# A change to a kernel

A Trainium2 kernel in Tile. Each change is traced through the code before it is run; then its result is given, and at the end why.

## The kernel

This version passes the check below.

~~~python
from collections import defaultdict
from contextlib import ExitStack
from functools import partial
from types import SimpleNamespace
import concourse.bass as bass
import concourse.tile as tile
from concourse import mybir
from concourse._compat import with_exitstack
F32 = mybir.dt.float32
AF = mybir.ActivationFunctionType
ALU = mybir.AluOpType
AX = mybir.AxisListType
PSUM = bass.MemoryType.PSUM
DRAM = bass.MemoryType.DRAM
P = 128
T = 512
DG = 32
SQ = 4
NP = 16
CC = 8
KEEP = 4
LAG = 7
EPS = 1e-5
@with_exitstack
def kernel_body(ctx: ExitStack, tc: tile.TileContext, a: dict, out: bass.AP):
    nc = tc.nc
    x = a["x"]
    B, C, H, W = x.shape
    L = H * W
    NCH = L // T
    DI = a["mlp_w1T"].shape[1]
    NH = DI // P
    NS = (a["x_wT"].shape[1] - a["dt_wT"].shape[0]) // 2
    NG = NS // SQ
    ND = P // DG
    R = a["dt_wT"].shape[0]
    NX = R + 2 * NS
    KC = a["conv_wT"].shape[0]
    HALO = KC - 1
    WF = W // 2 + 1
    NF = a["wg_wT"].shape[1]
    cpool = ctx.enter_context(tc.tile_pool(name="const", bufs=1))
    dpool = ctx.enter_context(tc.tile_pool(name="dram", bufs=1, space=DRAM))
    spool = ctx.enter_context(tc.tile_pool(name="stats", bufs=2))
    opool = ctx.enter_context(tc.tile_pool(name="outs", bufs=2, space=DRAM))
    def const(name, shape, src):
        t = cpool.tile(shape, F32, tag=name, name=name)
        nc.sync.dma_start(out=t, in_=src)
        return t
    def col(name):
        n = a[name].shape[0] // P
        return const(name, [P, n], a[name].rearrange("(j p) -> p j", p=P))
    def first_constants(s):
        s.b1 = col("mlp_b1")
        s.w2 = const("w2", [P, NH, C], a["mlp_w2T"].rearrange("(j p) c -> p j c", p=P))
        s.b2 = col("mlp_b2")
        win = s.win = const("win", [P, 2 * DI], a["in_wT"])
        wck = s.wck = const("wck", [P, KC, DI], a["conv_wT"].partition_broadcast(P))
        s.cb = col("conv_b")
        s.wx = const("wx", [P, NH, NX], a["x_wT"].rearrange("(j p) r -> p j r", p=P))
        s.wdt = const("wdt", [R, DI], a["dt_wT"])
        s.bdt = col("dt_b")
        s.ident = const("ident", [P, P], a["c_ident"])
        alog = const("alog", [P, NH * NG * ND], a["alog_q"])
        dvec = col("D")
        s.sel = const("sel", [P, DG], a["c_sel"])
        for t in range(KC):
            nc.vector.tensor_mul(wck[:, t, :], win[:, 0:DI], wck[:, t, :])
        amat = s.amat = cpool.tile([P, NH * NG * ND], F32, tag="amat", name="amat")
        nc.scalar.activation(amat, alog, AF.Exp)
        nc.vector.tensor_scalar_mul(amat, amat, -1.0)
        s.diag = cpool.tile([P, NH, P], F32, tag="diag", name="diag")
        for j in range(NH):
            nc.vector.tensor_scalar_mul(s.diag[:, j, :], s.ident, dvec[:, j : j + 1])
    def later_constants(s):
        s.wo = const("wo", [P, NH, C], a["out_wT"].rearrange("(j p) c -> p j c", p=P))
        s.gnw = col("gn_w")
        s.gnb = col("gn_b")
        s.g0 = const("g0", [P, P], a["c_g0"])
        s.g1 = const("g1", [P, P], a["c_g1"])
        s.gam = col("gn_gamma")
        s.bet = col("gn_beta")
        s.wagg = const("wagg", [P, 2, C], a["agg_wT"].rearrange("(j p) o -> p j o", p=P))
        s.bagg = col("agg_b")
        s.wwg = const("wwg", [P, NF], a["wg_wT"])
        s.bwg = const("bwg", [P, NF], a["wg_b"].partition_broadcast(P))
        s.resw = const("resw", [P, 1], a["residual_weight"].partition_broadcast(P))
        s.eps = cpool.tile([P, 1], F32, tag="eps", name="eps")
        nc.vector.memset(s.eps, EPS)
        s.ones = cpool.tile([P, P], F32, tag="ones", name="ones")
        nc.vector.memset(s.ones, 1.0)
    def later_products(s, psum):
        weff0 = s.weff0 = cpool.tile([P, C], F32, tag="weff0", name="weff0")
        nc.vector.tensor_scalar_mul(weff0, s.wagg[:, 0, :], s.gam[:, 0:1])
        nc.vector.scalar_tensor_tensor(weff0, s.wagg[:, 1, :], s.gam[:, 1:2], weff0, ALU.mult, ALU.add)
        s.bias0 = cpool.tile([P, 1], F32, tag="bias0", name="bias0")
        pb0 = psum("bias0")
        for j in range(2):
            nc.tensor.matmul(pb0[:, 0:1], s.wagg[:, j, :], s.bet[:, j : j + 1], start=j == 0, stop=j == 1)
        nc.vector.tensor_add(s.bias0, pb0[:, 0:1], s.bagg)
    w1 = const("w1", [P, DI], a["mlp_w1T"])
    wts = [cpool.tile([P, NF], F32, tag=f"wts{b}", name=f"wts{b}") for b in range(B)]
    x1 = [dpool.tile([C, H, W], F32, tag=f"x1_{b}", name=f"x1_{b}") for b in range(B)]
    x1flat = [t.rearrange("c h w -> c (h w)") for t in x1]
    xflat = x.rearrange("b c h w -> b c (h w)")
    stats, outs = {}, {}
    shared = SimpleNamespace(**{k: v for k, v in locals().items() if k not in ("ctx", "tc")})
    block0(tc, shared)
    block1(tc, shared)
def block0(tc, s):
    nc, B, NCH, NH, NS, NG, ND, R, NX, KC, HALO, C, L, NF, DI = (
        s.nc, s.B, s.NCH, s.NH, s.NS, s.NG, s.ND, s.R, s.NX, s.KC, s.HALO, s.C, s.L, s.NF, s.DI,
    )
    NT = T // P
    with ExitStack() as ctx:
        def pool(name, bufs, **kw):
            return ctx.enter_context(tc.tile_pool(name=name, bufs=bufs, **kw))
        p1 = pool("p1", 1)
        p2 = pool("p2", 2)
        hpool = pool("hb", 4)
        tiny = pool("tiny", 2)
        dbc = pool("dbc", 2, space=DRAM)
        psp = pool("psp", 2, space=PSUM)
        psy = pool("psy", 1, space=PSUM)
        pst = pool("pst", 1, space=PSUM)
        psd = pool("psd", 1, space=PSUM)
        def psum(n):
            return psp.tile([P, T], F32, tag="pp", name=f"pp_{n}")
        def turn_bank(n):
            return pst.tile([P, T], F32, tag="pt", name=f"pt_{n}")
        st = {}
        stats, outs = s.stats, s.outs
        def pre(k):
            b, i = divmod(k, NCH)
            d = st[k] = {}
            ps = {}
            def load():
                xt = d["xt"] = p1.tile([P, T], F32, tag="xt", name=f"xt_{k}")
                (nc.sync if k else nc.scalar).dma_start(out=xt, in_=s.xflat[b, :, i * T : (i + 1) * T])
            def h1_mm():
                for j in range(NH):
                    ps["h", j] = psum(f"h1_{k}_{j}")
                    nc.tensor.matmul(ps["h", j], s.w1[:, j * P : (j + 1) * P], d["xt"], start=True, stop=True)
            def h1_act():
                d["h1"] = p1.tile([P, NH, T], F32, tag="hd", name=f"h1_{k}")
                for j in range(NH):
                    nc.scalar.activation(d["h1"][:, j, :], ps["h", j], AF.Relu, bias=s.b1[:, j : j + 1])
            def xm_mm():
                ps["xm"] = psum(f"xm_{k}")
                for j in range(NH):
                    nc.tensor.matmul(ps["xm"], s.w2[:, j, :], d["h1"][:, j, :], start=j == 0, stop=j == NH - 1)
            def xm_act():
                xm = d["xm"] = p2.tile([P, HALO + T], F32, tag="xm", name=f"xm_{k}")
                if i == 0:
                    nc.vector.memset(xm[:, 0:HALO], 0.0)
                else:
                    nc.scalar.copy(xm[:, 0:HALO], st[k - 1]["xm"][:, T : T + HALO])
                nc.scalar.activation(xm[:, HALO:], ps["xm"], AF.Identity, bias=s.b2)
            def z_mm():
                for j in range(NH):
                    ps["z", j] = psum(f"z_{k}_{j}")
                    w = s.win[:, DI + j * P : DI + (j + 1) * P]
                    nc.tensor.matmul(ps["z", j], w, d["xm"][:, HALO:], start=True, stop=True)
            def z_act():
                d["zs"] = p2.tile([P, NH, T], F32, tag="zs", name=f"zs_{k}")
                for j in range(NH):
                    nc.scalar.copy(d["zs"][:, j, :], ps["z", j])
            def cv_mm(j):
                ps["cv", j] = psum(f"cv_{k}_{j}")
                for t in range(KC):
                    w = s.wck[:, t, j * P : (j + 1) * P]
                    nc.tensor.matmul(ps["cv", j], w, d["xm"][:, t : t + T], start=t == 0, stop=t == KC - 1)
            def silu_act():
                u = d["u"] = p2.tile([P, NH, T], F32, tag="u", name=f"u_{k}")
                for j in range(NH):
                    nc.scalar.activation(u[:, j, :], ps["cv", j], AF.Silu, bias=s.cb[:, j : j + 1])
            def z_silu():
                nc.scalar.activation(d["zs"], d["zs"], AF.Silu)
            def xd_mm():
                ps["xd"] = turn_bank(f"xd_{k}")
                for j in range(NH):
                    nc.tensor.matmul(
                        ps["xd"][0:NX, :], s.wx[:, j, :], d["u"][:, j, :], start=j == 0, stop=j == NH - 1
                    )
            def xd_act():
                xd = d["xd"] = p2.tile([NX, T], F32, tag="xd", name=f"xd_{k}")
                nc.scalar.copy(xd, ps["xd"][0:NX, :])
                bc = d["bc"] = dbc.tile([2, NS, T], F32, tag="bc", name=f"bc_{k}")
                nc.sync.dma_start(out=bc.rearrange("q s t -> (q s) t"), in_=xd[R:NX, :])
            def bc_load():
                for q, tag in enumerate("BC"):
                    t = d[tag] = p2.tile([P, NG - 1 + q, T], F32, tag=f"r{tag}", name=f"r{tag}_{k}")
                    rows = d["bc"][q, (1 - q) * SQ :, :].rearrange("(g s) t -> s g t", s=SQ)
                    for m in range(SQ):
                        nc.sync.dma_start(out=t[m * DG : (m + 1) * DG], in_=rows[m].partition_broadcast(DG))
            def dt_mm():
                for j in range(NH):
                    ps["dt", j] = psum(f"dt_{k}_{j}")
                    nc.tensor.matmul(
                        ps["dt", j], s.wdt[:, j * P : (j + 1) * P], d["xd"][0:R, :], start=True, stop=True
                    )
            def dt_act():
                delta = d["delta"] = p1.tile([P, NH, T], F32, tag="hd", name=f"delta_{k}")
                d["dd"] = dbc.tile([2, DI, T], F32, tag="dd", name=f"dd_{k}")
                for j in range(NH):
                    nc.scalar.activation(delta[:, j, :], ps["dt", j], AF.Softplus, bias=s.bdt[:, j : j + 1])
                for j in range(NH):
                    nc.sync.dma_start(out=d["dd"][0, j * P : (j + 1) * P, :], in_=delta[:, j, :])
            def xd_turn():
                ps["xt"] = turned(f"xdt_{k}")
                for t in range(NT):
                    nc.tensor.transpose(ps["xt"][:, t, 0:NX], d["xd"][:, t * P : (t + 1) * P], s.ident[0:NX, 0:NX])
            def xd_turn_act():
                d["xdt"] = p1.tile([P, NT, NX], F32, tag="xdt", name=f"xdt_{k}")
                nc.scalar.copy(d["xdt"], ps["xt"][:, :, 0:NX])
            def du_turn(h):
                ps["dut"] = turned(f"dut_{k}_{h}")
                for t in range(2):
                    for j in range(NH):
                        at = (2 * h + t) * P
                        nc.tensor.transpose(
                            ps["dut"][:, 2 * t + j, :], d["du"][:, j, at : at + P], s.ident
                        )
            def bt_act(h, n0, n1):
                if h == n0 == 0:
                    d["bt"] = p2.tile([P, NT, NH * ND, SQ, DG], F32, tag="bt", name=f"bt_{k}")
                for n in range(n0, n1):
                    t, q = divmod(n, SQ)
                    src = ps["dut"][:, 2 * t : 2 * t + 2, :].rearrange("p j (g d) -> p (j g) d", d=DG)
                    nc.scalar.activation(
                        d["bt"][:, 2 * h + t, :, q, :], src, AF.Copy, scale=d["xdt"][:, 2 * h + t, R + q : R + q + 1]
                    )
            def du_pool(j):
                if j == 0:
                    d["du"] = p1.tile([P, NH, T], F32, tag="du", name=f"du_{k}")
                du = d["du"][:, j, :]
                nc.gpsimd.tensor_tensor(du, d["delta"][:, j, :], d["u"][:, j, :], ALU.mult)
                nc.sync.dma_start(out=d["dd"][1, j * P : (j + 1) * P, :], in_=du)
            def rep_load(j):
                for q, tag in enumerate(("delta", "du")):
                    t = d[tag, j] = p2.tile([P, ND, T], F32, tag=f"r{tag}", name=f"r{tag}_{k}_{j}")
                    rows = d["dd"][q, j * P : (j + 1) * P, :].rearrange("(g d) t -> d g t", d=DG)
                    for m in range(SQ):
                        nc.sync.dma_start(out=t[m * DG : (m + 1) * DG], in_=rows)
            return [
                (-9, "pe", load), (-7, "pe", h1_mm), (-6, "act", h1_act), (-5, "pe", xm_mm), (-4, "act", xm_act),
                (0, "pe", partial(cv_mm, 0)), (1, "pe", partial(cv_mm, 1)), (2, "act", silu_act),
                (NP - 3, "pe", z_mm), (NP - 1, "act", z_act), (NP + 2, "act", z_silu), (3, "pe", xd_mm), (4, "act", xd_act), (5, "pe", dt_mm), (5, "pe", xd_turn),
                (5, "act", bc_load), (6, "act", dt_act), (7, "act", xd_turn_act), (7, "pool", partial(du_pool, 0)),
                (7, "pool", partial(du_pool, 1)), (8, "pe", partial(du_turn, 0)), (9, "act", partial(rep_load, 0)),
                (8, "pool", partial(bt_act, 0, 0, 1)), (9, "act", partial(bt_act, 0, 1, 5)),
                (10, "act", partial(bt_act, 0, 5, 8)), (11, "pe", partial(du_turn, 1)),
                (11, "pool", partial(bt_act, 1, 0, 1)), (12, "act", partial(bt_act, 1, 1, 2)),
                (13, "act", partial(bt_act, 1, 2, 5)), (14, "act", partial(bt_act, 1, 5, 8)),
                (16, "pe", partial(rep_load, 1)),
            ]
        def turned(n):
            return pst.tile([P, NT, P], F32, tag="pt", name=f"pt_{n}")
        def norming(k):
            return k >= NCH and 2 <= k % NCH < 2 + NCH // 2
        def place(r, p):
            return (p - r) % ND
        def by_vector(k, j, r, p):
            if norming(k):
                return p > 1 and (j, r, p) != (1, 2, 2)
            return p > 1 or (k % 2 == 1 and (j, r, p) == (1, 2, 1))
        def dbu(u):
            k, r = divmod(u, NH * NG)
            j, r = divmod(r, NG)
            d = st[k]
            hb = d["hb", j, r] = hpool.tile([P, ND, T], F32, tag="hb", name=f"hb_{k}_{j}_{r}")
            p = 1
            while p < NG:
                m = place(r, p)
                n = min(NG - p, ND - m)
                nc.gpsimd.tensor_tensor(
                    hb[:, p : p + n, :], d["du", j][:, m : m + n, :], d["B"][:, p - 1 : p - 1 + n, :], ALU.mult
                )
                p += n
        def pair(n):
            k, r = divmod(n, NP)
            u, p = divmod(r, ND // 2)
            j, r = divmod(u, NG)
            return k, j, r, 2 * p
        def dbu_turn(n):
            k, j, r, p = pair(n)
            d = st[k]
            if p == 0:
                b = d["b0"] = psd.tile([P, T], F32, tag="b0", name=f"b0_{k}_{j}_{r}")
                for t in range(NT):
                    src = d["bt"][:, t, j * ND + place(r, 0), :, :].rearrange("p s d -> p (s d)")
                    nc.tensor.transpose(b[:, t * P : (t + 1) * P], src, s.ident)
        def exps(n):
            k, j, r, p = pair(n)
            d = st[k]
            d["da", p] = [
                (psd if p + q else p2).tile([P, T], F32, tag=f"da{p + q}", name=f"da{p + q}_{k}_{j}_{r}")
                for q in range(2)
            ]
            for q in range(2):
                m = place(r, p + q)
                c = (j * NG + p + q) * ND + m
                nc.scalar.activation(d["da", p][q], d["delta", j][:, m, :], AF.Exp, scale=s.amat[:, c : c + 1])
        def scans(n):
            k, j, r, p = pair(n)
            d = st[k]
            hb = d["hb", j, r]
            das = d.pop(("da", p))
            dve = [q for q in range(2) if by_vector(k, j, r, p + q)]
            pool = [q for q in range(2) if q not in dve]
            last = d["last", j, r, p] = tiny.tile([P, 2], F32, tag=f"st{j}_{r}_{p}", name=f"st_{k}_{j}_{r}_{p}")
            if pool:
                h = p2.tile([P, 2, T], F32, tag="h", name=f"h_{k}_{j}_{r}_{p}", bufs=3)
            for q in range(2):
                b = hb[:, p + q, :] if p + q else d.pop("b0")
                init = 0.0 if k % NCH == 0 else st[k - 1]["last", j, r, p][:, q : q + 1]
                o = das[q] if q in dve else h[:, q, :]
                nc.vector.tensor_tensor_scan(o, das[q], b, init, ALU.mult, ALU.add)
            for q in dve:
                nc.vector.tensor_tensor(hb[:, p + q, :], das[q], d["C"][:, p + q, :], ALU.mult)
                nc.scalar.copy(last[:, q : q + 1], das[q][:, T - 1 : T])
            if pool:
                q = slice(pool[0], pool[-1] + 1)
                ps = slice(p + pool[0], p + pool[-1] + 1)
                nc.gpsimd.tensor_tensor(hb[:, ps, :], h[:, q, :], d["C"][:, ps, :], ALU.mult)
                todo[n + 1, "late"].append(partial(nc.scalar.copy, last[:, q], h[:, q, T - 1]))
        def sums(u):
            k, r = divmod(u, NH * NG)
            j, r = divmod(r, NG)
            d = st[k]
            if r == 0:
                y = d["y", j] = psy.tile([P, T], F32, tag="y", name=f"y_{k}_{j}")
                nc.tensor.matmul(y, s.diag[:, j, :], d["u"][:, j, :], start=True, stop=False)
            y = d["y", j]
            for p in range(ND):
                m = place(r, p)
                nc.tensor.matmul(
                    y[m * DG : (m + 1) * DG, :], s.sel, d["hb", j, r][:, p, :], start=False, stop=r == NG - 1
                )
        def post(k):
            b, i = divmod(k, NCH)
            d = st[k]
            def gate(j):
                nc.vector.tensor_mul(d["zs"][:, j, :], d["zs"][:, j, :], d["y", j])
            def o_mm():
                d["po"] = psum(f"o_{k}")
                for j in range(NH):
                    nc.tensor.matmul(d["po"], s.wo[:, j, :], d["zs"][:, j, :], start=j == 0, stop=j == NH - 1)
            def o_act():
                if i == 0:
                    stats[b] = s.spool.tile([P, NCH, 6], F32, tag="stats", name=f"stats_{b}")
                    outs[b] = s.opool.tile([C, L], F32, tag="ob", name=f"ob_{b}")
                d["o"] = p2.tile([P, T], F32, tag="o", name=f"o_{k}", bufs=3)
                nc.scalar.copy(d["o"], d["po"])
                nc.sync.dma_start(out=outs[b][:, i * T : (i + 1) * T], in_=d["o"])
            def o_stats():
                nc.vector.bn_stats(stats[b][:, i, :], d["o"])
                st.pop(k - 1, None)
            return [
                (26, "dve", partial(gate, 0)), (34, "dve", partial(gate, 1)), (36, "pe", o_mm), (37, "act", o_act),
                (50, "dve", o_stats),
            ]
        n_chunks = B * NCH
        todo = defaultdict(list)
        for k in range(n_chunks):
            for at, phase, f in pre(k) + post(k):
                todo[at + (k - 1) * NP, phase].append(f)
        todo[min(n for n, _ in todo), "end"].append(partial(s.first_constants, s))
        todo[4, "end"].append(partial(s.later_constants, s))
        todo[8, "end"].append(partial(s.later_products, s, psum))
        io = SimpleNamespace(big=p2, bufs=3, small=p1, psum=psum)
        def norm(i):
            c = (2 + i // 2) * NP
            return c - 3 + i % 2, c + 2, c + 3
        def agg(i):
            c = (2 + NCH // 2 + i // 2) * NP
            if c < NCH * NP:
                return c + 4, c + 7, c + 8, None
            c = i * NP
            return c + 9, c + 15, c + 15, turn_bank
        for b in range(B - 1):
            for at, phase, f in finish(s, io, b, NP + 7, norm, agg):
                todo[at + (b + 1) * NCH * NP, phase].append(f)
        for n in range(n_chunks * NP):
            todo[n - 1, "exps"].append(partial(exps, n))
            todo[n - 1, "turn"].append(partial(dbu_turn, n))
            todo[n, "scans"].append(partial(scans, n))
            if n % 2 == 0:
                todo[n - 2, "dbu"].append(partial(dbu, n // 2))
            else:
                todo[n + 2, "sums"].append(partial(sums, n // 2))
        slots = [n for n, _ in todo]
        with tc.manual_schedule():
            for n in range(min(slots), max(slots) + 1):
                for phase in ("turn", "sums", "pe", "exps", "late", "act", "pool", "dbu", "gate", "scans", "dve", "end"):
                    for f in todo[n, phase]:
                        f()
def group_norm(s, io, b, mat, which, stat, at, then):
    nc = s.nc
    g = {}
    def small(n, m=1):
        g[n] = io.small.tile([P, m], F32, tag=n, name=f"{n}_{which}_{b}")
        return g[n]
    def aggregate():
        nc.vector.bn_aggr(small("mv", 2), stat().rearrange("p n q -> p (n q)"))
    def mean_mm():
        ps = g["ps"] = io.psum(f"gm_{which}_{b}")
        nc.tensor.matmul(ps[:, 0:1], getattr(s, mat), g["mv"][:, 0:1], start=True, stop=True)
    def spread_act():
        mv = g["mv"]
        nc.scalar.copy(small("mean"), g["ps"][:, 0:1])
        q = small("q")
        nc.scalar.activation(q, mv[:, 0:1], AF.Square, scale=-1.0, bias=g["mean"])
        nc.scalar.activation(q, q, AF.Identity, bias=mv[:, 1:2])
    def var_mm():
        ps = g["ps"] = io.psum(f"gv_{which}_{b}")
        nc.tensor.matmul(ps[:, 0:1], getattr(s, mat), g["q"], start=True, stop=True)
    def root_act():
        nc.scalar.activation(small("rstd"), g["ps"][:, 0:1], AF.Sqrt, bias=s.eps)
    def invert():
        nc.vector.reciprocal(g["rstd"], g["rstd"])
        then(g["mean"], g["rstd"])
    return [
        (at, "dve", aggregate), (at, "end", mean_mm), (at + 1, "act", spread_act), (at + 3, "pe", var_mm),
        (at + 3, "act", root_act), (at + 3, "dve", invert),
    ]
def finish(s, io, b, first, norm, agg, add="dve"):
    nc, NCH, C, L, NF = s.nc, s.NCH, s.C, s.L, s.NF
    stats, outs = s.stats, s.outs
    g = {}
    def start(mean, rstd):
        for n in ("scale", "bias"):
            g[n] = io.small.tile([P, 1], F32, tag=n, name=f"{n}_{b}")
        nc.scalar.activation(g["scale"], s.gnw, AF.Identity, scale=rstd)
        nc.scalar.activation(g["bias"], mean, AF.Identity, scale=g["scale"])
        nc.scalar.activation(g["bias"], g["bias"], AF.Identity, scale=-1.0, bias=s.gnb)
        g["stat"] = io.small.tile([P, NCH, 6], F32, tag="stats1", name=f"stats1_{b}")
    def norm_load(i):
        xr = g["x", i] = io.big.tile([P, T], F32, tag="xr", name=f"xr_{b}_{i}")
        o = g["o", i] = io.big.tile([P, T], F32, tag="o", name=f"of_{b}_{i}", bufs=io.bufs)
        nc.sync.dma_start(out=xr, in_=s.xflat[b, :, i * T : (i + 1) * T])
        nc.sync.dma_start(out=o, in_=outs[b][:, i * T : (i + 1) * T])
    def norm_act(i):
        g["n", i] = io.psum(f"n_{b}_{i}")
        nc.scalar.activation(g["n", i], g["o", i], AF.Silu, bias=g["bias"], scale=g["scale"])
    def norm_dve(i):
        o = g["o", i]
        nc.vector.tensor_add(o, g.pop(("n", i)), g.pop(("x", i)))
        nc.sync.dma_start(out=s.x1flat[b][:, i * T : (i + 1) * T], in_=o)
    def norm_stats(i):
        nc.vector.bn_stats(g["stat"][:, i, :], g.pop(("o", i)))
    def middle(mean, rstd):
        g["mean"] = mean
        g["weff"] = io.small.tile([P, C], F32, tag="weff", name=f"weff_{b}")
        nc.scalar.activation(g["weff"], s.weff0, AF.Identity, scale=rstd)
        g["acc"] = io.small.tile([P, NCH], F32, tag="acc", name=f"acc_{b}")
    def bias_mm():
        g["ps"] = io.psum(f"bv_{b}")
        nc.tensor.matmul(g["ps"][:, 0:1], g["weff"], g["mean"], start=True, stop=True)
    def bias_act():
        g["bv"] = io.small.tile([P, 1], F32, tag="bv", name=f"bv_{b}")
        nc.scalar.activation(g["bv"], g["ps"][:, 0:1], AF.Identity, scale=-1.0, bias=s.bias0)
    def agg_load(i):
        x1 = g["x1", i] = io.big.tile([P, T], F32, tag="xr", name=f"x1_{b}_{i}")
        nc.sync.dma_start(out=x1, in_=s.x1flat[b][:, i * T : (i + 1) * T])
    def agg_mm(i, home):
        ps = g["pa", i] = (home or io.psum)(f"agg_{b}_{i}")
        nc.tensor.matmul(ps, g["weff"], g.pop(("x1", i)), start=True, stop=True)
    def agg_act(i):
        ps = g.pop(("pa", i))
        nc.scalar.activation(ps, ps, AF.Relu, bias=g["bv"], accum_out=g["acc"][:, i : i + 1])
    def pool_dve():
        g["pooled"] = io.small.tile([P, 1], F32, tag="pooled", name=f"pooled_{b}")
        nc.vector.reduce_sum(g["pooled"], g["acc"], axis=AX.X)
    def pool_act():
        g["pbc"] = io.small.tile([P, P], F32, tag="pbc", name=f"pbc_{b}")
        nc.scalar.activation(g["pbc"], s.ones, AF.Identity, scale=g["pooled"])
    def logits_mm():
        g["ps"] = io.psum(f"lg_{b}")
        nc.tensor.matmul(g["ps"][:, 0:NF], g["pbc"], s.wwg, start=True, stop=True)
    def logits_dve():
        lg = g["lg"] = io.small.tile([P, NF], F32, tag="lg", name=f"lg_{b}")
        mx = g["mx"] = io.small.tile([P, 1], F32, tag="mx", name=f"mx_{b}")
        nc.vector.scalar_tensor_tensor(lg, g["ps"][:, 0:NF], 1.0 / L, s.bwg, ALU.mult, ALU.add)
        nc.vector.reduce_max(mx, lg, axis=AX.X)
    def softmax_act():
        mx, lg = g["mx"], g["lg"]
        nc.scalar.mul(mx, mx, -1.0)
        total = g["total"] = io.small.tile([P, 1], F32, tag="total", name=f"total_{b}")
        nc.scalar.activation(lg, lg, AF.Exp, bias=mx, accum_out=total)
    def softmax_dve():
        nc.vector.reciprocal(g["total"], g["total"])
    def weights_act():
        nc.scalar.activation(s.wts[b], g["lg"], AF.Identity, scale=g["total"])
    todo = group_norm(s, io, b, "g0", 0, lambda: stats[b], first, start)
    for i in range(NCH):
        at = norm(i)
        todo += [
            (at[0], "pe", partial(norm_load, i)), (at[1], "act", partial(norm_act, i)),
            (at[2], add, partial(norm_dve, i)), (at[2], "end", partial(norm_stats, i)),
        ]
    c = at[2] + 5
    todo += group_norm(s, io, b, "g1", 1, lambda: g["stat"], c, middle)
    todo += [(c + 4, "pe", bias_mm), (c + 4, "act", bias_act)]
    for i in range(NCH):
        at = agg(i)
        todo += [
            (at[0], "dve", partial(agg_load, i)), (at[1], "pe", partial(agg_mm, i, at[3])),
            (at[2], "act", partial(agg_act, i)),
        ]
    c = at[2] + 1
    return todo + [
        (c, "dve", pool_dve), (c + 1, "act", pool_act), (c + 4, "pe", logits_mm), (c + 4, "dve", logits_dve),
        (c + 5, "act", softmax_act), (c + 6, "dve", softmax_dve), (c + 7, "act", weights_act),
    ]
def block1(tc, s):
    nc, B, C, H, W, WF, NF, NCH = s.nc, s.B, s.C, s.H, s.W, s.WF, s.NF, s.NCH
    HH = H // 2
    filt = s.a["filt_w"].rearrange("f c h w q -> h f c (w q)")
    with ExitStack() as ctx:
        def pool(name, bufs, **kw):
            return ctx.enter_context(tc.tile_pool(name=name, bufs=bufs, **kw))
        p1 = pool("fc", 1)
        p2 = pool("f2", 2)
        psa = pool("psa", 1, space=PSUM)
        psx = pool("psx", 2, space=PSUM)
        psr = pool("psr", 1, space=PSUM)
        psz = pool("psz", 2, space=PSUM)
        pso = pool("pso", 1, space=PSUM)
        psf = pool("psf", 1, space=PSUM)
        def const(name, shape):
            t = p1.tile(shape, F32, tag=name, name=name)
            nc.sync.dma_start(out=t, in_=s.a[name])
            return t
        fh = const("c_fh", [H, 2 * WF])
        fwr = const("c_fwr", [W, 2 * WF])
        fwi = const("c_fwi", [W, 2 * WF])
        ihc = const("c_ihc", [H, H])
        ihs = const("c_ihs", [H, H])
        iw = const("c_iw", [W, W])
        sign = const("c_sign", [W, 2 * HH]).rearrange("w (o r k) -> w o r k", o=1, r=2)
        small = pool("small", 1)
        io = SimpleNamespace(
            big=pool("big", 4), bufs=4, small=small, psum=lambda n: psf.tile([P, T], F32, tag="pf", name=f"pf_{n}")
        )
        def norm(i):
            t = 9 + 3 * (i // 2) + i % 2
            return t - 3, t, t + 1
        t1 = norm(NCH - 1)[2] + 14
        todo = defaultdict(list)
        steps = finish(s, io, B - 1, 0, norm, lambda i: (t1 + i - 3, t1 + i, t1 + i, None), "add")
        for at, phase, f in steps:
            todo[at, phase].append(f)
        spare = max(at for at, _ in todo) // 3 + 2
        groups = list(range(0, C, CC))
        wait = groups[: -(-spare // (B - 1))]
        rest = groups[len(wait) :]
        kept, late = wait[-KEEP + 1 :], wait[: -KEEP + 1]
        units = [(c0, b) for c0 in wait for b in range(B - 1)] + [(c0, B - 1) for c0 in kept]
        for n, c0 in enumerate(rest):
            units += [(c0, b) for b in range(B)]
            for c1 in late[n * len(late) // len(rest) : (n + 1) * len(late) // len(rest)]:
                units.append((c1, B - 1))
        N = len(units)
        u = [SimpleNamespace() for _ in units]
        spans = []
        for n, (c0, b) in enumerate(units):
            ft = next((x for x in spans if x.c0 == c0 and (n - x.last == 1 or (c0 in kept and b == B - 1))), None)
            if ft is None:
                ft = SimpleNamespace(c0=c0, first=n)
                spans.append(ft)
            ft.last = n
            u[n].ft = ft
        loads = defaultdict(list)
        for k, ft in enumerate(spans):
            at = ft.first - 4
            if k >= KEEP:
                at = max(at, spans[k - KEEP].last)
            loads[max(at, 0)].append(ft)
        def load_filter(ft):
            ft.t = p2.tile([H, NF, CC, 2 * WF], F32, tag="ft", name=f"ft_{ft.first}", bufs=KEEP)
            for f in range(NF):
                nc.sync.dma_start(out=ft.t[:, f], in_=filt[:, f, ft.c0 : ft.c0 + CC, :])
        def load(n):
            if n < N:
                c0, b = units[n]
                u[n].xt = p2.tile([H, CC, W], F32, tag="xt1", name=f"xt1_{n}", bufs=6)
                nc.sync.dma_start(out=u[n].xt, in_=s.x1[b][c0 : c0 + CC].rearrange("c h w -> h c w"))
        def term(n, f):
            if 0 <= n < N:
                tag, bufs = ("term", 3) if f else ("wb", 2)
                t = p2.tile([H, CC, 2 * WF], F32, tag=tag, name=f"{tag}_{n}_{f}", bufs=bufs)
                nc.scalar.activation(t, u[n].ft.t[:, f], AF.Copy, scale=s.wts[units[n][1]][0:H, f : f + 1])
                u[n].terms = [t] if f == 0 else u[n].terms + [t]
        def mix(n, f):
            if 0 <= n < N:
                wb = u[n].terms[0]
                nc.gpsimd.tensor_tensor(wb, wb, u[n].terms[f], ALU.add)
        blocks = [(0, 3), (3, 3), (6, 2)]
        v = [SimpleNamespace() for _ in range(3 * N)]
        def block(f):
            def at(t):
                if 0 <= t < 3 * N:
                    f(v[t], t // 3, *blocks[t % 3])
            return at
        def images(tile_):
            return tile_.rearrange("p c r k -> p c (r k)")
        @block
        def over_h(e, n, m, k):
            e.pa = psa.tile([W, 3, 2, WF], F32, tag="pa", name=f"pa_{n}_{m}")
            for q in range(k):
                nc.tensor.matmul(images(e.pa)[:, q], u[n].xt[:, m + q, :], fh, start=True, stop=True)
            e.sa = p2.tile([W, 3, 2, H], F32, tag="sa", name=f"sa_{n}_{m}")
            nc.scalar.copy(e.sa[:, 0:k, :, 0:HH], e.pa[:, 0:k, :, 0:HH])
        @block
        def conjugates(e, n, m, k):
            o = e.sa[:, 0:k, :, HH:]
            nc.vector.tensor_tensor(o, e.pa[:, 0:k, :, 1:], sign.to_broadcast([W, k, 2, HH]), ALU.mult)
        @block
        def over_w(e, n, m, k):
            e.px = psx.tile([H, 3, 2, WF], F32, tag="px", name=f"px_{n}_{m}")
            for q in range(k):
                nc.tensor.matmul(images(e.px)[:, q], e.sa[:, q, 0, :], fwr, start=True, stop=False)
                nc.tensor.matmul(images(e.px)[:, q], e.sa[:, q, 1, :], fwi, start=False, stop=True)
            e.xs = p2.tile([H, 2, 3, WF], F32, tag="xs", name=f"xs_{n}_{m}")
            nc.scalar.activation(e.xs[:, 1, 0:k], e.px[:, 0:k, 1], AF.Copy, scale=2.0)
            nc.scalar.activation(e.xs[:, 0, 0:k], e.px[:, 0:k, 0], AF.Square)
            nc.scalar.activation(e.px[:, 0:k, 1], e.px[:, 0:k, 1], AF.Square)
        @block
        def products(e, n, m, k):
            sq = psr.tile([H, 2, 3, WF], F32, tag="sq", name=f"sq_{n}_{m}")
            nc.vector.tensor_tensor(sq[:, 1, 0:k], e.px[:, 0:k, 0], e.xs[:, 1, 0:k], ALU.mult)
            nc.vector.tensor_tensor(sq[:, 0, 0:k], e.xs[:, 0, 0:k], e.px[:, 0:k, 1], ALU.subtract)
            if m == 0:
                u[n].p = [p2.tile([H, 2, CC, WF], F32, tag=f"pr{q}", name=f"pr{q}_{n}") for q in range(2)]
            wv = u[n].terms[0].rearrange("h c (k q) -> h q c k", q=2)
            for q in range(2):
                w = wv[:, q : q + 1, m : m + k, :].to_broadcast([H, 2, k, WF])
                nc.vector.tensor_tensor(u[n].p[q][:, :, m : m + k, :], sq[:, :, 0:k], w, ALU.mult)
        def sums(n):
            if 0 <= n < N:
                y1, y2 = u[n].y = [p2.tile([H, CC, W], F32, tag=f"y{q}", name=f"y{q}_{n}") for q in range(2)]
                pr, pi = u[n].p
                nc.gpsimd.tensor_tensor(y1[:, :, 0:WF], pr[:, 0], pi[:, 1], ALU.subtract)
                nc.gpsimd.tensor_tensor(y2[:, :, 0:WF], pi[:, 0], pr[:, 1], ALU.add)
        def copies(n):
            if 0 <= n < N:
                y1, y2 = u[n].y
                nc.scalar.activation(y2[:, :, WF:], y1[:, :, 1 : WF - 1], AF.Copy, scale=-1.0)
                nc.scalar.copy(y1[:, :, WF:], y2[:, :, 1 : WF - 1])
        @block
        def back_h(e, n, m, k):
            y1, y2 = u[n].y
            e.pz = psz.tile([W, 3, H], F32, tag="pz", name=f"pz_{n}_{m}")
            for q in range(k):
                nc.tensor.matmul(e.pz[:, q, :], y1[:, m + q, :], ihc, start=True, stop=False)
                nc.tensor.matmul(e.pz[:, q, :], y2[:, m + q, :], ihs, start=False, stop=True)
        @block
        def evict(e, n, m, k):
            e.sz = p2.tile([W, 3, H], F32, tag="sz", name=f"sz_{n}_{m}")
            nc.vector.tensor_copy(e.sz[:, 0:k], e.pz[:, 0:k])
        @block
        def back_w(e, n, m, k):
            e.po = pso.tile([H, 3, W], F32, tag="po", name=f"po_{n}_{m}")
            for q in range(k):
                nc.tensor.matmul(e.po[:, q, :], e.sz[:, q, :], iw, start=True, stop=True)
        @block
        def residual(e, n, m, k):
            if m == 0:
                u[n].ot = p2.tile([H, CC, W], F32, tag="ot", name=f"ot_{n}")
            o, xt = u[n].ot[:, m : m + k], u[n].xt[:, m : m + k]
            nc.vector.scalar_tensor_tensor(o, xt, s.resw[0:H], e.po[:, 0:k], ALU.mult, ALU.add)
            if m + k == CC:
                c0, b = units[n]
                nc.sync.dma_start(out=s.out[b, c0 : c0 + CC].rearrange("c h w -> h c w"), in_=u[n].ot)
        with tc.manual_schedule():
            load(0)
            for t in range(3 * N + LAG + 3):
                n, i = divmod(t, 3)
                if i == 0:
                    for ft in loads[n]:
                        load_filter(ft)
                    load(n + 1)
                    if n == 0:
                        for f in range(NF):
                            term(0, f)
                            if f:
                                mix(0, f)
                over_h(t)
                evict(t - LAG - 1)
                residual(t - LAG - 2)
                conjugates(t)
                products(t - 2)
                for f in todo[t, "add"]:
                    f()
                over_w(t - 1)
                back_h(t - LAG)
                back_w(t - LAG - 1)
                if i == 0:
                    if n:
                        term(n, 3)
                        mix(n, 2)
                    copies(n - 2)
                elif i == 1:
                    term(n + 1, 0)
                    term(n + 1, 1)
                    if n:
                        mix(n, 3)
                else:
                    term(n + 1, 2)
                    sums(n - 1)
                    mix(n + 1, 1)
                for phase in ("pe", "act", "dve", "end"):
                    for f in todo[t, phase]:
                        f()
def _layout(inputs):
    import numpy as np
    v = {k: np.asarray(x) for k, x in inputs.items()}
    p0 = {k[len("L0_conv_"):]: x for k, x in v.items() if k.startswith("L0_conv_")}
    p1 = {k[len("L1_conv_"):]: x for k, x in v.items() if k.startswith("L1_conv_")}
    _, C, H, W = v["x"].shape
    out = {
        "x": v["x"],
        "mlp_w1T": p0["mlp_w1"].T,
        "mlp_w2T": p0["mlp_w2"].T,
        "in_wT": p0["in_proj_w"].T,
        "conv_wT": p0["conv_w"][:, 0, :].T,
        "alog_q": p0["A_log"].reshape(2, 4, 32, 4, 4).transpose(4, 2, 0, 3, 1).reshape(128, 32),
        "x_wT": p0["x_proj_w"].T,
        "dt_wT": p0["dt_proj_w"].T,
        "dt_b": p0["dt_proj_b"],
        "out_wT": p0["out_proj_w"].T,
        "agg_wT": p1["agg_w"].T,
        "wg_wT": p1["wg_w"].T,
        "residual_weight": p1["residual_weight"].reshape(1),
    }
    for k in ("mlp_b1", "mlp_b2", "conv_b", "D", "gn_w", "gn_b"):
        out[k] = p0[k]
    for k in ("gn_gamma", "gn_beta", "agg_b", "wg_b", "filt_w"):
        out[k] = p1[k]
    def groups(n):
        g = np.arange(C) // (C // n)
        return (g[:, None] == g[None, :]) * (n / C)
    def angle(n, rows, cols):
        return 2 * np.pi * ((np.asarray(rows)[:, None] * np.asarray(cols)[None, :]) % n) / n
    h, w, k = np.arange(H), np.arange(W), np.arange(W // 2 + 1)
    ah, aw, ai = angle(H, h, h), angle(W, w, k), angle(W, k, w)
    half = np.concatenate([h[: H // 2 + 1], H + h[: H // 2 + 1]])
    rows = np.concatenate([h[: H // 2], h[: H // 2 - 1 : -1]])
    out["filt_w"] = out["filt_w"][:, :, rows]
    twice = np.where((k == 0) | (k == W // 2), 1.0, 2.0)[:, None]
    consts = {
        "c_ident": np.eye(C),
        "c_sel": np.tile(np.eye(32), (4, 1)),
        "c_g0": groups(4),
        "c_g1": groups(16),
        "c_fh": np.concatenate([np.cos(ah), -np.sin(ah)], 1)[:, half] / np.sqrt(H),
        "c_fwr": np.concatenate([np.cos(aw), -np.sin(aw)], 1) / np.sqrt(W),
        "c_fwi": np.concatenate([np.sin(aw), np.cos(aw)], 1) / np.sqrt(W),
        "c_ihc": np.cos(ah)[rows] / np.sqrt(H),
        "c_ihs": -np.sin(ah)[rows] / np.sqrt(H),
        "c_sign": np.tile(np.repeat([1.0, -1.0], H // 2), (W, 1)),
        "c_iw": np.concatenate([twice * np.cos(ai), -2.0 * np.sin(ai[1:-1])], 0) / np.sqrt(W),
    }
    out |= {k: np.asarray(x, np.float32) for k, x in consts.items()}
    return {k: np.ascontiguousarray(x) for k, x in out.items()}
def kernel(**inputs):
    import numpy as _np
    import concourse.bacc as _bacc
    from concourse.bass_utils import run_bass_kernel_spmd as _run
    nc = _bacc.Bacc("TRN2", target_bir_lowering=False, num_devices=1)
    arrays, args = {}, {}
    for name, v in _layout(inputs).items():
        arrays[f"in_{name}"] = v
        args[name] = nc.dram_tensor(f"in_{name}", v.shape, mybir.dt.from_np(v.dtype), kind="ExternalInput").ap()
    shape = arrays["in_x"].shape
    out = nc.dram_tensor("out_0", shape, F32, kind="ExternalOutput").ap()
    with tile.TileContext(nc) as tc:
        kernel_body(tc, args, out)
    r = _run(nc, [arrays], core_ids=[0])
    return _np.asarray(r.results[0]["out_0"])
~~~

## The check

Each version is built for the chip and then run in the instruction-level simulator with its race detector on. The run must end, and the outputs must be finite and agree with the reference within bounds. A version can fail by a data race, a semaphore race, a deadlock, NaN or inf, wrong values, a read of memory that it has not written, or a refusal by the build. The simulator fills memory that was never written with NaN and refuses most reads of bytes that still belong to an earlier tile. Tile gives a tile its slot at its first write; tiles of one tag take their slots in the order in which the code first writes them, while other ready work may be reordered; a deadlock over slots is found when the kernel is built.

## Change 1, to the kernel above

~~~diff
--- before.py
+++ after.py
@@ -85,6 +85,13 @@
         s.wwg = const("wwg", [P, NF], a["wg_wT"])
         s.bwg = const("bwg", [P, NF], a["wg_b"].partition_broadcast(P))
         s.resw = const("resw", [P, 1], a["residual_weight"].partition_broadcast(P))
+        s.fh = const("c_fh", [H, 2 * WF], a["c_fh"])
+        s.fwr = const("c_fwr", [W, 2 * WF], a["c_fwr"])
+        s.fwi = const("c_fwi", [W, 2 * WF], a["c_fwi"])
+        s.ihc = const("c_ihc", [H, H], a["c_ihc"])
+        s.ihs = const("c_ihs", [H, H], a["c_ihs"])
+        s.iw = const("c_iw", [W, W], a["c_iw"])
+        s.sign = const("c_sign", [W, H], a["c_sign"])
         s.eps = cpool.tile([P, 1], F32, tag="eps", name="eps")
         nc.vector.memset(s.eps, EPS)
         s.ones = cpool.tile([P, P], F32, tag="ones", name="ones")
@@ -183,7 +190,7 @@
                         ps["xd"][0:NX, :], s.wx[:, j, :], d["u"][:, j, :], start=j == 0, stop=j == NH - 1
                     )
             def xd_act():
-                xd = d["xd"] = p2.tile([NX, T], F32, tag="xd", name=f"xd_{k}")
+                xd = d["xd"] = p1.tile([NX, T], F32, tag="xd", name=f"xd_{k}")
                 nc.scalar.copy(xd, ps["xd"][0:NX, :])
                 bc = d["bc"] = dbc.tile([2, NS, T], F32, tag="bc", name=f"bc_{k}")
                 nc.sync.dma_start(out=bc.rearrange("q s t -> (q s) t"), in_=xd[R:NX, :])
@@ -520,7 +527,6 @@
     with ExitStack() as ctx:
         def pool(name, bufs, **kw):
             return ctx.enter_context(tc.tile_pool(name=name, bufs=bufs, **kw))
-        p1 = pool("fc", 1)
         p2 = pool("f2", 2)
         psa = pool("psa", 1, space=PSUM)
         psx = pool("psx", 2, space=PSUM)
@@ -528,17 +534,8 @@
         psz = pool("psz", 2, space=PSUM)
         pso = pool("pso", 1, space=PSUM)
         psf = pool("psf", 1, space=PSUM)
-        def const(name, shape):
-            t = p1.tile(shape, F32, tag=name, name=name)
-            nc.sync.dma_start(out=t, in_=s.a[name])
-            return t
-        fh = const("c_fh", [H, 2 * WF])
-        fwr = const("c_fwr", [W, 2 * WF])
-        fwi = const("c_fwi", [W, 2 * WF])
-        ihc = const("c_ihc", [H, H])
-        ihs = const("c_ihs", [H, H])
-        iw = const("c_iw", [W, W])
-        sign = const("c_sign", [W, 2 * HH]).rearrange("w (o r k) -> w o r k", o=1, r=2)
+        fh, fwr, fwi, ihc, ihs, iw = s.fh, s.fwr, s.fwi, s.ihc, s.ihs, s.iw
+        sign = s.sign.rearrange("w (o r k) -> w o r k", o=1, r=2)
         small = pool("small", 1)
         io = SimpleNamespace(
             big=pool("big", 4), bufs=4, small=small, psum=lambda n: psf.tile([P, T], F32, tag="pf", name=f"pf_{n}")
@@ -573,10 +570,10 @@
             u[n].ft = ft
         loads = defaultdict(list)
         for k, ft in enumerate(spans):
-            at = ft.first - 4
+            at = max(ft.first - 4, min(k, 1))
             if k >= KEEP:
                 at = max(at, spans[k - KEEP].last)
-            loads[max(at, 0)].append(ft)
+            loads[at].append(ft)
         def load_filter(ft):
             ft.t = p2.tile([H, NF, CC, 2 * WF], F32, tag="ft", name=f"ft_{ft.first}", bufs=KEEP)
             for f in range(NF):
@@ -681,12 +678,12 @@
                     for ft in loads[n]:
                         load_filter(ft)
                     load(n + 1)
-                    if n == 0:
-                        for f in range(NF):
-                            term(0, f)
-                            if f:
-                                mix(0, f)
                 over_h(t)
+                if t == 0:
+                    for f in range(NF):
+                        term(0, f)
+                        if f:
+                            mix(0, f)
                 evict(t - LAG - 1)
                 residual(t - LAG - 2)
                 conjugates(t)
~~~

### Trace

1. The hunks in order.
 - `later_constants` gains seven `const` tiles in `cpool` (bufs=1): `c_fh`, `c_fwr`, `c_fwi`, `c_ihc`, `c_ihs`, `c_iw`, `c_sign`. Each adds a DMA on the sync queue during block 0.
 - `xd_act` takes tag `xd` from `p1` (one slot) instead of `p2` (two).
 - `block1` drops pool `fc` and its local `const`.
 - `block1` reads `s.fh` … `s.iw`, and `sign` comes from `s.sign.rearrange(...)`.
 - The filter load unit becomes `max(ft.first - 4, min(k, 1))`, and the outer clamp at 0 is gone.
 - The unit 0 `term`/`mix` calls move behind `over_h(0)`.

2. Sizes are needed first. `alog_q` reshapes to (2,4,32,4,4), so NH=2, ND=4, NG=4, NS=16. `term(n, 3)` and the unrolled mixes give NF=4. `pa` is [W,3,2,WF] in one 2 KiB bank, which with blocks of three images fits WF=65 (390 floats) and H=W=128. `conjugates` needs H-HH = WF-1, so 64 = 64. L=16384 and NCH=32. R=8, NX=40 and KC=4 are taken as the usual widths, since the input shapes are not printed.

3. B matters for the load hunk. In block 1, `norm(31)` gives 9+45+1=55, hence (52,55,56). Then t1=70, `agg(31)` is at 101, c=102, and the last step is at 109. `spare` = 109//3+2 = 38, against 16 groups. With B=2, `wait` would be all 16 groups and `rest` empty, so the late units of the last image would never be formed. B=3 needs 19 groups, which also leaves `rest` empty. The unchanged kernel passes, so B is at least 4. With B=4, `wait` has 13 groups and `rest` has 3.

4. Space in block 0, bytes per partition.
 - `const`: w1 1024, w2 1024, win 2048, wck 4096, wx 320, wdt 1024, ident 512, alog 128, sel 128, amat 128, diag 1024, wo 1024, g0 and g1 1024, wagg 1024, ones 512, weff0 512, fifteen small tiles at 32 = 480, `wts` 128. Sum 16160.
 - `stats`: 2×768 = 1536.
 - `p1` before: xt 2048, hd 4096, xdt 640, du 4096, norm tiles 352+1920. Sum 13152.
 - `p2` before: xm 4160, zs 8192, u 8192, xd 4096, rB 12288, rC 16384, bt 32768, rdelta 16384, rdu 16384, da0 4096, h 12288, o 6144, xr 4096. Sum 145472.
 - `hb` 4×8192 = 32768; `tiny` 16 tags × 2 × 32 = 1024.
 Total before: 16160+1536+13152+145472+32768+1024 = 210112. The Trainium skill's SBUF page gives about 208 KiB usable, 212992.

5. The change adds 3×544 (520 padded to 32) plus 4×512 = 3680, and takes away 2048 for the second `xd` slot. The new total is 211744, which leaves 1248 bytes. Without the `xd` move the total would be 213792 and would not fit, so the two hunks belong together. The fit is narrow, and the usable figure is stated as approximate.

6. Space in block 1: ft 66560, xt1 24576, term 12480, wb 8320, sa 6144, xs 3136, pr 16640, y 16384, sz 3072, ot 8192, big 16384, small about 2272. Sum about 184160. With `const` and `stats` at 21376 it is about 205500. The constants only moved pools, so this total is unchanged and fits.

7. Does one `xd` slot deadlock or clobber? Chunk k writes `xd` at offset 4 with `nc.scalar.copy(xd, ps["xd"][0:NX, :])`. Its readers are the `bc` DMA from `xd[R:NX, :]` issued in the same function, `dt_mm` at offset 5 and `xd_turn` at offset 5. No later function names `d["xd"]`; `xd_turn_act` reads PSUM and `bt_act` reads `xdt`. The next write is at offset 20, so every reader precedes it in program order, and Tile makes the copy wait for their release. None of those readers depends on the next chunk's `xd`. `p1` has tags `xt`, `hd`, `xdt`, `du` and those of the norm tiles, so tag `xd` collides with none. First trip, middle trip and last trip have the same shape. Closed.

8. The new constants: names `H`, `W`, `WF` inside `later_constants` resolve to the `kernel_body` locals, set before the call. `a["c_fh"]` and the others are keys of `_layout`. Shapes: c_fh takes 65+65 = 130 columns by `half`, c_fwr and c_fwi 130, ihc and ihs 128×128. iw has 65+63 = 128 rows. c_sign is W × 2·(H//2) = W × H, so `[W, H]` equals the old `[W, 2 * HH]`. The rearrange needs 2·k = 128, k = 64, as before.

9. Who writes them before the first read? `todo[4, "end"]` runs `later_constants` inside block 0, and block 1 is traced after `block0` returns. The namespace `s` is the same `shared` object, so `s.fh` exists. `cpool` is entered in `kernel_body` and outlives both blocks. The matmuls that read `fh` depend on its DMA through the tile. The seven DMAs write fresh one-slot tiles, so they wait on no slot and cannot hold up the sync queue in a cycle. `p1` in `block1` was used only by the removed `const`.

10. Filter loads, B=4. The spans of `wait` have first 0, 3, 6, 9, … A filter is first read by `term(n + 1, 0)` at i=1 of unit first-1, so its load must be traced at unit first-1 or sooner.
 - k=0: max(-4, 0) = 0; `load_filter` runs before the unit 0 terms.
 - k=1: max(-1, 1) = 1, against a first read at unit 2. Good.
 - k=2: max(2, 1) = 2, first read at unit 5. k=3: 5.
 - k=4: max(8, spans[0].last=2) = 8, first 12.
 - Later spans: `min(k,1)`=1 never binds, so the kept and late spans keep their old units.
 Could a key be negative without the clamp? `min(k, 1)` is at least 0, so no. A larger B only moves span 1 later. B=2 would leave `u[1].ft.t` unset at unit 0, but step 3 excludes it.

11. Slot order of `ft`: spans 0, 1, 2, 3 load at 0, 1, 2, 5 into four free slots, in the same order as before. The fifth, at unit 8, follows all reads of span 0. No cycle arises.

12. The moved terms: `t == 0` is the same trip as the old `i == 0`, `n == 0`. `over_h(0)` puts three matmuls and one ScalarE copy ahead of the terms. The matmuls need `u[0].xt`, whose DMA `load(0)` is traced before the loop, and `fh`. The terms need span 0's filter and `wts[0]`. Neither needs data from the other. Tag `term` has three slots for f=1, 2, 3 and `wb` has one of two in use. `products(0)` comes at t=2, behind `mix(0, 3)`, so `terms[0]` is complete. `conjugates(0)` still follows `over_h(0)`. `term(1, 1)` takes the slot of f=1, whose reader `mix(0, 1)` is already traced.

13. No PSUM tag or bank changes. The riskiest items are the single `xd` slot, closed by the readers at offset 5 against a rewrite at offset 20, and the 1248 bytes left in block 0. The later filter load closes by span 1 starting at unit 3 or later. No fault was found, and the version is expected to build and give the same values.

Verdict before the run: it passes the check (chance of passing: 88 in 100).

### Result

The version passed the check. It also gave the right result on a Trainium2 chip.

## Why change 1 passed

A near version was refused by the build:

~~~text
ValueError: Not enough space for pool "tiny" with 1 kb per partition, max_allocated=0 in MemoryType.SB. There was 0.0625 kb per partition left
  Pool allocated at kernel.py:124
  line 776, in kernel: kernel_body(tc, args, out)
~~~

From that version to this one:

~~~diff
--- before.py
+++ after.py
@@ -191,5 +191,5 @@
                     )
             def xd_act():
-                xd = d["xd"] = p2.tile([NX, T], F32, tag="xd", name=f"xd_{k}")
+                xd = d["xd"] = p1.tile([NX, T], F32, tag="xd", name=f"xd_{k}")
                 nc.scalar.copy(xd, ps["xd"][0:NX, :])
                 bc = d["bc"] = dbc.tile([2, NS, T], F32, tag="bc", name=f"bc_{k}")
~~~

The easiest place to break was SBUF space in block 0. The seven transform constants now sit in `cpool`, which stays allocated beside block 0's pools. At 32-byte padding they take 3×544 + 4×512 = 3680 bytes per partition.

The near version kept `p2.tile([NX, T], ..., tag="xd")`, two slots of 2048 bytes. Its message says `tiny` needs 1 kb (16 tags × 2 × 32 bytes) with 0.0625 kb, 64 bytes, left, so it was 960 bytes short. Taking the tile from `p1` gives back one slot, 2048 bytes, so `tiny` fits with 1088 to spare. The deciding rule, that all open pools must fit one partition, comes from the message; the sizes come from the code.

One slot is enough. `xd_act` writes it at offset 4, and its readers are the `bc` DMA in the same function and `dt_mm` and `xd_turn` at offset 5. The next chunk writes it at offset 20, and none of those readers needs the next chunk's `xd`, so the wait closes no cycle.

The later filter load holds too: with B=4, the smallest batch that step 3 allows, the second span starts at unit 3 and is first read by `term(n + 1, 0)` at unit 2, while its load comes at unit 1; a larger B moves its start later. The moved unit 0 terms still precede `products` for block 0, called at t=2.

The trace in hindsight. The forecast was right. Steps 4, 5 and 7 decided it: the space sum, the tie between the two hunks, and the lifetime of the single `xd` slot. Step 5 is false in "leaves 1248 bytes", which step 13 repeats: the message's 64 bytes left before `tiny` give 64 + 2048 - 1024 = 1088. The near version was 960 bytes over, where step 5's figures give 213792 - 212992 = 800. The 160-byte gap lies in the total or in the limit; no message says which. Step 2 guessed R, NX and KC, and the sum rested on them. The result settles the doubt over the narrow fit and over the one-slot `xd`.

To carry over. When constants move from a later block's pool into one that stays open throughout, add up the earlier block's pools in padded bytes. When a tile drops to one slot to pay for them, check that its last reader comes before its next write and depends on nothing after it.
